# A change to a kernel

A Trainium2 kernel in raw Bass. Each change is traced through the code before it is run; then its result is given, and at the end why.

## The inputs

From the reference program:

~~~python
kernel_name = 'mk_recurrent_d2_jaxref_r8_415e50'
~~~

The reference program's inputs, by name, type and shape:

~~~text
L0_attn_x: float32 [8, 512, 128]
L0_attn_Wg: float32 [128, 128]
L0_attn_bg: float32 [128]
L0_attn_Wv: float32 [128, 128]
L0_attn_bv: float32 [128]
L0_attn_Wd: float32 [128, 128]
L0_attn_bd: float32 [128]
L0_ffn_macro_w: float32 [128, 4]
L0_ffn_micro_w: float32 [4, 128, 2]
L0_ffn_gate_w: float32 [8, 128, 256]
L0_ffn_up_w: float32 [8, 128, 256]
L0_ffn_down_w: float32 [8, 256, 128]
L1_attn_Wq: float32 [128, 128]
L1_attn_bq: float32 [128]
L1_attn_Wk: float32 [128, 128]
L1_attn_bk: float32 [128]
L1_attn_Wv: float32 [128, 128]
L1_attn_bv: float32 [128]
L1_attn_Wo: float32 [128, 128]
L1_attn_bo: float32 [128]
L1_ffn_gate_w: float32 [8, 128]
L1_ffn_w1: float32 [8, 128, 128]
L1_ffn_w2: float32 [8, 128, 128]
L1_ffn_w3: float32 [8, 128, 128]
L1_ffn_w1s: float32 [1, 128, 128]
L1_ffn_w2s: float32 [1, 128, 128]
L1_ffn_w3s: float32 [1, 128, 128]
~~~

## The kernel

This version passes the check below. Parts that the changes do not touch are left out, as marked.

~~~python
import math
from contextlib import ExitStack
import concourse.bass as bass
from concourse import mybir
ALU = mybir.AluOpType
ACT = mybir.ActivationFunctionType
AX_X = mybir.AxisListType.X
F32 = mybir.dt.float32
I32 = mybir.dt.int32
U32 = mybir.dt.uint32
F32R = mybir.dt.float32r
P = 128
SEQS = 8
TPS = 4
SEQ = TPS * P
TILES = SEQS * TPS
HALVES = 2
HT = TILES // HALVES
HSEQ = SEQS // HALVES
# ... lines 20 to 35 left out
FT1 = TOPK1 * HT + E1 - 1
QUAD = 4
QUADS = -(-FT1 // QUAD)
# ... lines 39 to 45 stand in the diff
MAGIC = float(1 << 23)
C_ID, C_LOWER, C_CAUSAL, C_ONES = (i * P for i in range(4))
C_FALL = C_CAUSAL + SEQ
# ... lines 49 to 54 left out
):
    ctx = ExitStack()
    with ctx:
        def sb(name, shape, dt=F32):
            return ctx.enter_context(nc.sbuf_tensor(name, shape, dt))
        def sem(name):
            return ctx.enter_context(nc.semaphore(name))
# ... lines 62 to 66 left out
        out_t = out.rearrange("b (t p) d -> b p t d", p=P)
# ... lines 68 to 71 left out
        ps = ctx.enter_context(nc.psum_tensor("ps", [P, 8, 512], F32))
# ... lines 73 to 81 left out
        a1w = sb("a1w", [P, 3 * P])
        a1b = sb("a1b", [P, 3])
        a1bn = sb("a1bn", [P, 2])
        a1b1 = sb("a1b1", [P, 2])
# ... lines 86 to 106 left out
            new = [sb(*b) for b in last]
            return old + (new[:-1] if short > 0 else new)
        xa = sb("xa", [P, TILES, P])
# ... lines 110 to 116 stand in the diff
        sT = sb("sT", [P, TILES, P])
        xn1T = sT[:, :, :].rearrange("p t d -> p (t d)")
        ya = xnT[:, :].rearrange("p (t d) -> p t d", d=P)
# ... lines 120 to 141 left out
        tg, tv, e_qk, gy = in_one_place(
# ... lines 143 to 150 left out
        mv1 = sb("mv1", [P, 2, TPS, 2])
        var1 = sb("var1", [P, 2, TPS])
        rstd1 = sb("rstd1", [P, 2, TPS])
        vo = sb("vo", [P, 2, TPS, P + 1])
        lg = sb("lg", [P, HALVES, HT, E1])
        e1 = sb("e1", [P, HT, E1])
        ahead = sb("ahead", [P, 2 * TPS, E1, E1])
# ... lines 158 to 161 left out
        den = sb("den", [P, TPS])
# ... lines 163 to 187 left out
        sorted1_sb = (sorted1_sb0, sorted1_sb1)
        xnb = (xnb0, sT[:, 0:HT, :])
        lgT, td, scan, rows1_0 = in_one_place(
            [[("lgT", [NR, 2, SEQ], F32), ("td", [P, 2, SEQ], F32), ("scan", [P, 2, SEQ], F32)]],
            [("rows1_0", [P, 24, P], F32)])
        LEFT = TILES - HT - GROUPS + 1
        def row1(h, t, pick_k):
            if h > 0:
                return rows1_1[:, TOPK1 * t + pick_k, :]
            if pick_k > 0:
                return rows1_0[:, t, :]
            return sorted_sb[:, SORTED + t, 0:P] if t < LEFT else rows1_0[:, HT + t - LEFT, :]
        names = """dummy_set warm consts_in attn0_in attn1_in experts0_in down0_in experts1_in zeroed zeroed1 zero_tile pool_const
            chain vars rstds normed turned xnT_ready routed lgT_ready lg_turned scored rows_ready
# ... lines 202 to 208 stand in the diff
            r_turned r_xT r_gu r_sg r_h r_hturned r_hT r_down r_y
            o_sum o_silu o_xo""".split()
        s = {n: sem(n) for n in names}
        x_in = [sem(f"x_in{q}") for q in range(SEQS)]
# ... lines 213 to 219 stand in the diff
        gathered1 = [sem(f"gathered1_{q}") for q in range(SEQS)]
        def wait(eng, name, value):
            if not (isinstance(value, int) and value <= 0):
                eng.wait_ge(s[name] if isinstance(name, str) else name, value)
        FREE = 16
        scattered = [sem(f"scattered{h}") for h in range(HALVES)]
        def seq_of(tiles, q):
# ... lines 227 to 232 stand in the diff
            return slice(CHUNK * c, min(CHUNK * (c + 1), FT1))
        def picks(k):
            h, j = divmod(k, HSEQ)
# ... lines 236 to 238 left out
        def _(sp):
            for q in range(SEQS):
                sp.dma_start(xa[:, TPS * q:TPS * (q + 1), :], x_t[q]).then_inc(x_in[q], 16)
                if q == 0:
                    sp.dma_start(cst[:, :], consts).then_inc(s["consts_in"], 16)
                    sp.dma_start(r0[:, :], router0).then_inc(s["consts_in"], 16)
            sp.dma_start(a0w[:, :], attn0_w).then_inc(s["attn0_in"], 16)
            sp.dma_start(a0b[:, :], attn0_b).then_inc(s["attn0_in"], 16)
            sp.wait_ge(s["zero_tile"], 1)
            sp.dma_start(sorted_rows.rearrange("(p n r) c -> p n (r c)", p=P, r=2),
                         zero_rows[:, :].unsqueeze(1).broadcast_to([P, SORTED // 2, 2 * ROW])).then_inc(s["zeroed"], 16)
            for to, src in ((a1w, attn1_w), (a1b, attn1_b), (wo, wo1), (bo, bo1)):
                sp.dma_start(to[:, :], src).then_inc(s["attn1_in"], 16)
            sp.dma_start(w0_raw[:, :], gate_up0).then_inc(s["experts0_in"], 16)
            sp.dma_start(w0d[:, :], down0).then_inc(s["down0_in"], 16)
            sp.dma_start(vg_w[:, P:P + E1], w13[:, (2 * E1 + 2) * P:]).then_inc(s["experts1_in"], 16)
# ... lines 255 to 259 left out
            sp.dma_start(w13_shared[:, :], w13[:, W13:W13 + 2 * P]).then_inc(s["experts1_in"], 16)
            sp.dma_start(w2s[:, :], w2).then_inc(s["experts1_in"], 16)
            for h in range(HALVES):
                sp.wait_ge(scattered[h], 16 * HT)
                n = slice(FT * h, FT * (h + 1))
                sp.dma_start(sorted_sb[:, n, :], rows_t[:, n, :]).then_inc(sorted_in[h], 16)
            sp.dma_start(sorted1_rows.rearrange("(p n r) c -> p n (r c)", p=P, r=2),
                         zero_rows[:, 0:2 * P].unsqueeze(1).broadcast_to([P, HALVES * FT1 // 2, 2 * P])).then_inc(s["zeroed1"], 16)
            for h in range(HALVES):
                sp.wait_ge(s["f_y"], FT * (h + 1))
                n = slice(FT * h, FT * (h + 1))
                sp.dma_start(y_t[:, n, :], sorted_sb[:, n, 0:P]).then_inc(y_stored[h], 16)
            sp.wait_ge(y_stored[1], 16)
            for h in range(HALVES):
                sp.wait_ge(scattered1[h], 16 * TOPK1 * HT)
                for c in range(CHUNKS):
                    n = chunk_tiles(c)
                    sp.dma_start(sorted1_sb[h][:, n, :],
                                 rows1_t[:, FT1 * h + n.start:FT1 * h + n.stop, :]).then_inc(sorted1_in[h][c], 16)
                for c in range(CHUNKS):
                    n = chunk_tiles(c)
                    sp.wait_ge(s["r_y"], QUADS * h + 2 * (c + 1))
                    sp.dma_start(y1_t[:, FT1 * h + n.start:FT1 * h + n.stop, :],
# ... lines 283 to 290 stand in the diff
        @block.gpsimd
        def _(pool):
            pool.memset(minus_half[:, :], -0.5).then_inc(s["pool_const"], 1)
            pool.memset(zero_rows[:, :], 0.0).then_inc(s["zero_tile"], 1)
            pool.memset(vo[:, :, :, P:P + 1], 1.0).then_inc(s["pool_const"], 1)
            pool.wait_ge(s["pool_const"], 2)
            for q in range(SEQS):
# ... lines 298 to 309 left out
            for g in range(GROUPS):
                pool.wait_ge(s["w0_rounded"], g + 1)
                c = slice(2 * GU0 * g, 2 * GU0 * (g + 1))
                pool.tensor_tensor(w0_rest[:, c], w0_raw[:, c], w0_round[:, c].bitcast(F32),
                                   ALU.subtract).then_inc(s["w0_split"], 1)
            def row_at_hand(n, par):
                wait(pool, "f_turned", n - 1)
                wait(pool, "f_w", n - 1)
# ... lines 318 to 324 left out
            pool.wait_ge(s["slots_ready"], HALVES)
            pool.wait_ge(s["rows_ready"], SEQS)
# ... lines 327 to 333 left out
            def gather(b):
                pool.wait_ge(y_stored[b // HSEQ], 16)
                for t in range(TPS * b, TPS * (b + 1)):
                    pool.indirect_dma_start(
                        ya[:, t, :], None, sorted_y[0:FT * P * (b // HSEQ + 1)],
                        bass.IndirectOffsetOnAxis(ap=slot[:, t:t + 1], axis=0)).then_inc(gathered[b], 16)
            def rstd_of(k):
                pool.wait_ge(s["c_var"], k + 1)
                pool.tensor_tensor(rstd1[:, k % 2, :], var1[:, k % 2, :], minus_half[:, 0:TPS],
                                   ALU.pow).then_inc(s["c_rstd"], 1)
            def scatter1(h, t, pick_k):
                pool.indirect_dma_start(
                    sorted1_rows, bass.IndirectOffsetOnAxis(ap=slot1[:, h, pick_k, t:t + 1], axis=0),
                    row1(h, t, pick_k), None).then_inc(scattered1[h], 16)
            def gather1(k, pick_k):
                h, j = divmod(k, HSEQ)
                for t in range(TPS):
                    pool.indirect_dma_start(
# ... lines 352 to 365 stand in the diff
            gather(7)
            pool.wait_ge(s["zeroed1"], 16)
            pool.wait_ge(s["slots1_ready"], 1)
            for j in range(HSEQ):
                pool.wait_ge(s["c_rows"], j + 1)
                for t in range(TPS * j, TPS * (j + 1)):
                    for pick_k in range(TOPK1):
                        scatter1(0, t, pick_k)
                    if t % 3 == 2 and t < 3 * HSEQ:
                        rstd_of(HSEQ + t // 3)
            pool.wait_ge(s["slots1_ready"], 2)
            for j in range(HSEQ):
                pool.wait_ge(s["c_rows"], HSEQ + j + 1)
# ... lines 379 to 387 left out
        def _(act):
            act.wait_ge(s["dummy_set"], 1)
            nc.scalar.activation(dummy[:, 1:2], dummy[:, 0:1], ACT.Silu).then_inc(s["warm"], 1)
            def xnT_out(h, j):
                act.wait_ge(s["turned"], HSEQ * h + j + 1)
                q = HSEQ * h + j
                nc.scalar.copy(xnT[:, q * SEQ:(q + 1) * SEQ], ps[:, j, :]).then_inc(s["xnT_ready"], 1)
# ... lines 395 to 415 left out
            def rec_tanh(q, par):
                act.wait_ge(s["rec_mm"], q + 1)
                wait(act, "rec_scan", q - 1)
# ... lines 419 to 422 left out
            def rec_out(q, par):
                act.wait_ge(s["rec_turned"], q + 1)
                nc.scalar.copy(seq_of(sT, q), ps[:, 6 + par, :].rearrange("p (t d) -> p t d", d=P)).then_inc(s["rec_out"], 1)
# ... lines 426 to 440 left out
            act.wait_ge(s["rows_ready"], SEQS)
# ... lines 442 to 446 left out
            def gate_silu(n, par):
                act.wait_ge(s["f_gate"], n + 1)
                wait(act, "f_h", n - 1)
# ... lines 450 to 464 left out
            def late_slot(n):
# ... lines 466 to 468 left out
                if n - 1 < SPLIT:
                    h0T_out(n - 1, 1 - n % 2)
                else:
                    h0T_late(n - 1)
                if n - 2 >= SPLIT:
# ... lines 474 to 480 stand in the diff
                act.wait_ge(s["c_turned"], k + 1)
                nc.scalar.copy(xn1T[:, SEQ * k:SEQ * (k + 1)], ps[:, 5, :]).then_inc(s["c_xT"], 1)
            def softmax_exp(h):
                act.wait_ge(s["c_lgm"], 2 * (h + 1))
                wait(act, "c_score", h)
                nc.scalar.activation(e1[:, :, :], lg[:, h, :, :], ACT.Exp).then_inc(s["c_exp"], 1)
            def scaled_rows(k):
                h, j = divmod(k, HSEQ)
                act.wait_ge(s["c_score"], h + 1)
                for t in range(TPS * j, TPS * (j + 1)):
                    nc.scalar.activation(row1(h, t, 1), row1(h, t, 0), ACT.Copy, scale=score[:, 1, t:t + 1])
                for t in range(TPS * j, TPS * (j + 1)):
                    last = nc.scalar.activation(row1(h, t, 0), row1(h, t, 0), ACT.Copy, scale=score[:, 0, t:t + 1])
                last.then_inc(s["c_rows"], 1)
            def qk_relu(k):
# ... lines 496 to 502 stand in the diff
                nc.scalar.activation(e_qk[:, :, :], e_qk[:, :, :], ACT.Exp, scale=-1.0).then_inc(s["c_expq"], 1)
            def shared_silu(k):
                act.wait_ge(s["c_sgate"], k + 1)
                wait(act, "c_hsh", k)
                nc.scalar.activation(hs[:, 0, :], ps[:, 3, :], ACT.Silu).then_inc(s["c_sgs"], 1)
            def shared_out(k):
                act.wait_ge(s["c_sy"], k + 1)
                nc.scalar.copy(seq_of(sT, k), ps[:, 3, :].rearrange("p (t d) -> p t d", d=P)).then_inc(s["c_ysh"], 1)
            sxT_out(0, 0)
            rec_out(SEQS - 2, 0)
            rec_out(SEQS - 1, 1)
            experts0_slot(0, 0, before=0)
            experts0_slot(1, 1)
            with act.Fori(1, SPLIT // 2 - 1) as i:
                experts0_slot(2 * i, 0)
# ... lines 518 to 563 stand in the diff
                w = P * len(quad_tiles(n % QUADS))
                nc.scalar.copy(xsT[:, n % 2, 0:w], ps[:, 6, 0:w]).then_inc(s["r_xT"], 1)
            def routed_silu(n):
# ... lines 567 to 573 stand in the diff
                act.wait_ge(s["r_hturned"], n + 1)
                wait(act, "r_down", n - 1)
                w = P * len(quad_tiles(n % QUADS))
                nc.scalar.copy(hrT[:, n % 2, 0:w], ps[:, 5, 0:w]).then_inc(s["r_hT"], 1)
            for h in range(HALVES):
                n0, n1 = QUADS * h, QUADS * (h + 1)
# ... lines 580 to 587 left out
            def final_silu(k):
                act.wait_ge(s["o_sum"], 2 * (k + 1))
# ... lines 590 to 600 stand in the diff
        def _(pe):
            pe.wait_ge(s["consts_in"], 32)
# ... lines 603 to 607 left out
            def route(h, j):
# ... lines 609 to 612 left out
                pe.matmul(ps[0:NR, 4 + j % 2, :], r0[:, :], xnT[:, q * SEQ:(q + 1) * SEQ],
# ... lines 614 to 646 left out
            def rec_project(q, par):
                wait(pe, "rec_act", q - 1)
# ... lines 649 to 659 left out
            pe.wait_ge(s["scored"], HALVES)
            pe.wait_ge(s["attn1_in"], 16 * 4)
            pe.wait_ge(s["bias1_ready"], 1)
# ... lines 663 to 670 left out
            pe.wait_ge(s["tot_out"], HALVES)
# ... lines 672 to 678 left out
            pe.wait_ge(s["group_ready"], HALVES)
# ... lines 680 to 702 left out
            def down(n, par):
                g = group_of(behind[par])
                pe.wait_ge(s["f_hTs"], n + 1)
                wait(pe, "f_y", n)
# ... lines 707 to 745 left out
            def turn_xn1(k):
                pe.wait_ge(s["c_xn"], k + 1)
                wait(pe, "c_lg", k)
                h, j = divmod(k, HSEQ)
                if h > 0:
                    pe.wait_ge(s["tot1_out"], h)
                for t in range(TPS):
                    last = pe.transpose(ps[:, 5, t * P:(t + 1) * P], row1(h, TPS * j + t, 0), ident)
                last.then_inc(s["c_turned"], 1)
            def logits(k):
                pe.wait_ge(s["c_xT"], k + 1)
                for t in range(TPS):
                    last = pe.matmul(ps[:, 5, t * E1:(t + 1) * E1], xn1T[:, SEQ * k + t * P:SEQ * k + (t + 1) * P],
                                     vg_w[:, P:P + E1], start=True, stop=True)
                last.then_inc(s["c_logit"], 1)
            def place1(h):
                pe.wait_ge(s["counted1"], h + 1)
                pe.wait_ge(s["c_lg"], HSEQ * (h + 1))
                pe.matmul(ps[:, 5, 0:E1], lower, cum1[:, :, HT - 1], start=True, stop=True)
                pe.matmul(ps[:, 5, E1:2 * E1], ones, cum1[:, :, HT - 1], start=True, stop=True).then_inc(s["placed1"], 1)
            pe.reg_load(at_hand[0], group[0:1, 0:1])
            pe.wait_ge(s["rec_out"], FREE + SEQS - 2)
            turn_rows(0, 0)
            rec_turn(SEQS - 2, 0)
            pe.wait_ge(s["rec_act"], SEQS)
            gate(0, 0)
            rec_turn(SEQS - 1, 1)
# ... lines 773 to 775 left out
            pe.wait_ge(s["rec_out"], FREE + SEQS)
            turn_rows(1, 1)
            experts0_slot(1, 1, before=1)
            with pe.Fori(1, SPLIT // 2 - 1) as i:
                experts0_slot(2 * i, 0)
                experts0_slot(2 * i + 1, 1)
            pe.wait_ge(sorted_in[1], 16)
            for n in range(SPLIT - 2, SORTED):
# ... lines 784 to 803 stand in the diff
                last.then_inc(s["c_v"], 1)
            def shared_in(k):
                xT = xn1T[:, SEQ * k:SEQ * (k + 1)]
# ... lines 807 to 827 stand in the diff
                pe.wait_ge(s["c_hsh"], k + 1)
                for t in range(TPS):
# ... lines 830 to 865 stand in the diff
                if q % 2 == 0:
                    pe.wait_ge(sorted1_in[h][q // 2], 16)
                wait(pe, "r_xT", n)
# ... lines 869 to 871 left out
            def gate_up(n):
                h, q = divmod(n, QUADS)
# ... lines 874 to 884 stand in the diff
                pe.wait_ge(s["r_h"], n + 1)
                wait(pe, "r_hT", n)
                for i, t in enumerate(quad_tiles(n % QUADS)):
                    last = pe.transpose(ps[:, 5, i * P:(i + 1) * P], hr[:, n % 2, i * P:(i + 1) * P], ident)
                last.then_inc(s["r_hturned"], 1)
            def routed_down(n):
                pe.wait_ge(s["r_hT"], n + 1)
                wait(pe, "r_y", n)
                for i, t in enumerate(quad_tiles(n % QUADS)):
                    e = pe.snap(of_tile[n % 3][i], min_val=0, max_val=(E1 - 1) * P)
                    last = pe.matmul(ps[:, 7, i * P:(i + 1) * P], hrT[:, n % 2, i * P:(i + 1) * P],
# ... lines 896 to 901 stand in the diff
                pe.wait_ge(s["experts_ready"], h + 1)
                turn_sorted(n0)
# ... lines 904 to 910 left out
                        turn_hidden(n - 1)
                routed_down(n1 - 2)
# ... lines 913 to 924 stand in the diff
            def link(ins):
                chain[0] += 1
# ... lines 927 to 930 left out
            def stats(q):
                tiles = range(TPS * q, TPS * (q + 1))
                dve.wait_ge(x_in[q], 16)
                for t in tiles:
                    last = nc.vector.bn_stats(st[:, t, :], xa[:, t, :])
# ... lines 936 to 1013 left out
            nc.vector.tensor_scalar(a0bh[:, :], a0b[:, :], 0.5, None, ALU.mult).then_inc(s["bias0_ready"], 1)
# ... lines 1015 to 1017 left out
            nc.vector.tensor_scalar(bv_cols[:, :], ones, a1b[:, 2:3], None, ALU.mult).then_inc(s["bias1_ready"], 1)
            def rec_scan(q, par):
                dve.wait_ge(s["rec_act"], q + 1)
                nc.vector.tensor_scalar(td[:, par, :], td[:, par, :], 0.499, 0.5, ALU.mult, ALU.add).then_inc(s["rec_x"], 1)
                nc.vector.scalar_tensor_tensor(tg[:, par, :], tg[:, par, :], 1.0, tv[:, par, :],
                                               ALU.add, ALU.mult).then_inc(s["rec_x"], 1)
                dve.wait_ge(s["rec_x"], 2 * q + 2)
                wait(dve, "rec_turned", q - 1)
                nc.vector.tensor_tensor_scan(scan[:, par, :], td[:, par, :], tg[:, par, :], 0.0,
                                             ALU.mult, ALU.add).then_inc(s["rec_scan"], 1)
# ... lines 1028 to 1041 left out
            def weights(n, par):
                dve.wait_ge(s["f_row"], n + 1)
                wait(dve, "f_h", n - 1)
                nc.vector.tensor_copy(sw[:, par, :], srow[:, par, P:ROW]).then_inc(s["f_w"], 1)
            def rest_of_rows(n, par):
                dve.wait_ge(s["f_xT"], n + 1)
                nc.vector.tensor_tensor(sx_rest[:, par, :], ps[:, 7, 0:P], sx_round[:, par, :].bitcast(F32),
                                        ALU.subtract).then_inc(s["f_xr"], 1)
            def hidden(n, par):
                dve.wait_ge(s["f_sg"], n + 1)
                wait(dve, "f_hT", n - 1)
# ... lines 1053 to 1069 left out
            def hidden_late(n):
                par = n % 2
                dve.wait_ge(s["f_sg"], n + 1)
                wait(dve, "f_hT", n - 1)
# ... lines 1074 to 1079 left out
            def late_slot(n):
                par = n % 2
                if n + 1 < SPLIT:
# ... lines 1083 to 1085 left out
                if n - 2 < SPLIT:
                    result(n - 2)
                if n < SPLIT:
                    hidden(n, par)
                else:
                    hidden_late(n)
# ... lines 1092 to 1097 stand in the diff
                    last = nc.vector.bn_stats(st1[:, k % 2, t, :], xa[:, TPS * k + t, :])
                link(last)
                for t in range(TPS):
                    last = nc.vector.bn_aggr(mv1[:, k % 2, t, :], st1[:, k % 2, t, :])
                link(last)
                nc.vector.tensor_scalar(var1[:, k % 2, :], mv1[:, k % 2, :, 1], LN_EPS, None, ALU.add).then_inc(s["c_var"], 1)
            def normalised(k):
                h, j = divmod(k, HSEQ)
                dve.wait_ge(s["c_rstd"], k + 1)
                for t in range(TPS):
                    last = nc.vector.tensor_scalar(row1(h, TPS * j + t, 0), xa[:, TPS * k + t, :], mv1[:, k % 2, t, 0:1],
                                                   rstd1[:, k % 2, t:t + 1], ALU.subtract, ALU.mult)
                last.then_inc(s["c_xn"], 1)
            def logits_out(k):
                h, j = divmod(k, HSEQ)
                dve.wait_ge(s["c_logit"], k + 1)
                nc.vector.tensor_copy(lg[:, h, TPS * j:TPS * (j + 1), :],
                                      ps[:, 5, 0:TPS * E1].rearrange("p (t e) -> p t e", e=E1)).then_inc(s["c_lg"], 1)
            def ranks(p):
                h, j = divmod(p, 2)
                n = 2 * TPS
                part = slice(n * j, n * (j + 1))
                lp = lg[:, h, part, :]
                dve.wait_ge(s["c_lg"], 2 * (p + 1))
                link(nc.vector.tensor_reduce(rm[:, :], lp, AX_X, ALU.max))
                nc.vector.tensor_tensor(lp, lp, rm[:, :].unsqueeze(2).broadcast_to([P, n, E1]),
                                        ALU.subtract).then_inc(s["c_lgm"], 1)
                pairs = [P, n, E1, E1]
                dve.wait_ge(s["c_lgm"], p + 1)
                link(nc.vector.tensor_tensor(ahead[:, :, :, :], lp.unsqueeze(2).broadcast_to(pairs),
                                             lp.unsqueeze(3).broadcast_to(pairs), ALU.subtract))
                flat = ahead[:, :, :, :].rearrange("p t e o -> p t (e o)")
                before = cst[:, C_BEFORE:CONSTS].unsqueeze(1).broadcast_to([P, n, E1 * E1])
                link(nc.vector.tensor_tensor(flat, flat, before, ALU.is_gt))
                link(nc.vector.tensor_reduce(rank[:, :, :], ahead[:, :, :, :], AX_X, ALU.add))
                nc.vector.tensor_scalar(sel1[:, part, :], rank[:, :, :], float(TOPK1), None, ALU.is_lt)
                for pick_k in range(TOPK1):
                    last = nc.vector.tensor_scalar(oh1[:, pick_k, part, :], rank[:, :, :], float(pick_k), None, ALU.is_equal)
                link(last)
# ... lines 1137 to 1142 left out
            def scores_of(h):
                dve.wait_ge(s["c_exp"], h + 1)
                wait(dve, "c_rows", HSEQ * h)
# ... lines 1146 to 1151 left out
                nc.vector.tensor_tensor(score[:, :, :], score[:, :, :], rs[:, :].unsqueeze(1).broadcast_to([P, TOPK1, HT]),
                                        ALU.mult).then_inc(s["c_score"], 1)
# ... lines 1154 to 1156 left out
            def slots1(h):
# ... lines 1158 to 1163 left out
                link(nc.vector.scalar_tensor_tensor(base1[:, :], base1[:, :], float(P), tot1[:, 0:E1], ALU.mult, ALU.add))
                link(nc.vector.tensor_scalar(base1[:, :], base1[:, :], float(h * FT1 * P - 1), None, ALU.add))
                link(nc.vector.tensor_tensor(where1[:, :, :], cum1[:, :, :],
                                             base1[:, :].unsqueeze(2).broadcast_to([P, E1, HT]), ALU.add))
                link(nc.vector.tensor_tensor(
                    found1[:, :, :, :], oh1[:, :, :, :],
                    where1[:, :, :].rearrange("p e t -> p t e").unsqueeze(1).broadcast_to([P, TOPK1, HT, E1]), ALU.mult))
                link(nc.vector.tensor_reduce(slot1_f[:, :, :], found1[:, :, :, :], AX_X, ALU.add))
                nc.vector.tensor_copy(slot1[:, h, :, :], slot1_f[:, :, :]).then_inc(s["slots1_ready"], 1)
                if h == 0:
                    link(nc.vector.tensor_tensor_scan(tile1[:, :], ones[0:1, 0:FT1], ones[0:1, 0:FT1], -1.0, ALU.mult, ALU.add))
                link(nc.vector.tensor_tensor(past1[:, :, :], tile1[:, :].unsqueeze(2).broadcast_to([1, FT1, E1 - 1]),
                                             ends1[0:1, 0:E1 - 1].unsqueeze(1).broadcast_to([1, FT1, E1 - 1]), ALU.is_ge))
# ... lines 1177 to 1183 stand in the diff
                nc.vector.tensor_tensor(vo[:, k % 2, :, 0:P], ps[:, 2, :].rearrange("p (t c) -> p t c", c=P),
                                        bv_wo[:, :].unsqueeze(1).broadcast_to([P, TPS, P]), ALU.add).then_inc(s["c_vo"], 1)
# ... lines 1186 to 1192 stand in the diff
                dve.wait_ge(s["c_sup"], k + 1)
# ... lines 1194 to 1221 stand in the diff
            def routed_out(n):
                h, q = divmod(n, QUADS)
                dve.wait_ge(s["r_down"], n + 1)
                tiles = quad_tiles(q)
                nc.vector.tensor_copy(sorted1_sb[h][:, tiles.start:tiles.stop, :],
                                      ps[:, 7, 0:P * len(tiles)].rearrange("p (t c) -> p t c", c=P)).then_inc(s["r_y"], 1)
            def total(k):
                dve.wait_ge(gathered1[k], 16 * TPS * TOPK1)
                dve.wait_ge(s["c_ysh"], k + 1)
                sums = fy[:, 2 * TPS * (k % 2):2 * TPS * (k % 2) + TPS, :]
                nc.vector.tensor_tensor(sums, seq_of(sT, k), picks(k)[:, 0], ALU.add).then_inc(s["o_sum"], 1)
                dve.wait_ge(s["o_sum"], 2 * k + 1)
                nc.vector.tensor_tensor(sums, sums, picks(k)[:, 1], ALU.add).then_inc(s["o_sum"], 1)
            def result1(k):
# ... lines 1236 to 1243 stand in the diff
            experts0_slot(0, 0, before=0)
            experts0_slot(1, 1, before=1)
            with dve.Fori(1, SPLIT // 2 - 1) as i:
                experts0_slot(2 * i, 0)
                experts0_slot(2 * i + 1, 1)
# ... lines 1249 to 1306 stand in the diff
                    routed_hidden(n)
                    if n > n0 + 1:
# ... lines 1309 to 1322 stand in the diff
                    result1(k - 1)
            result1(SEQS - 1)
# ... lines 1325 to 1374 left out
~~~

## The check

Each version is built for the chip and then run in the instruction-level simulator with its race detector on. The run must end, and the outputs must be finite and agree with the reference within bounds. A version can fail by a data race, a semaphore race, a deadlock, NaN or inf, wrong values, a read of memory that it has not written, or a refusal by the build. The simulator fills memory that was never written with NaN and refuses most reads of bytes that still belong to an earlier tile.

## Change 1, to the kernel above

~~~diff
--- before.py
+++ after.py
@@ -39,7 +39,8 @@
 CHUNK = 2 * QUAD
 CHUNKS = -(-FT1 // CHUNK)
 SPLIT = 20
-FRONT_AT = 26
+GATED_AT = (25, 27, 29, 31)
+TURNED_AT = (28, 30, 32, 34)
 LN_EPS = 1e-5
 TOPK_EPS = 1e-9
 ATT_EPS = 1e-6
@@ -110,7 +111,7 @@
         xnT = sb("xnT", [P, SEQS * SEQ])
         sorted_sb, sorted1_sb0, xo = in_one_place(
             [[("sorted_sb", [P, FT + TILES, ROW], F32)]],
-            [("sorted1_sb0", [P, FT1, P], F32), ("xo", [P, SEQ], F32)])
+            [("sorted1_sb0", [P, FT1, P], F32), ("xo", [P, 2, SEQ], F32)])
         rows = sorted_sb[:, FT:FT + TILES, :]
         slot = sb("slot", [P, TILES], U32)
         group = sb("group", [1, SORTED], I32)
@@ -202,7 +203,7 @@
             counted placed tot_out slots_ready group_ready bias0_ready bias1_ready
             rec_mm rec_act rec_x rec_scan rec_turned rec_out fused fused_out
             w0_rounded w0_split f_row f_turned f_w f_xT f_xr f_gate f_up f_sg f_h f_hT f_hTs f_down f_y
-            c_gy c_var c_rstd c_xn c_turned c_xT c_logit c_lg c_lgm c_exp c_score c_rows
+            c_gy c_var c_rstd c_xnp c_xn c_turned c_xT c_logit c_lg c_lgm c_exp c_score c_rows
             c_q c_k c_relu c_expq c_qkT c_v c_vo
             c_a c_at c_num c_s1 c_sgate c_sup c_sgs c_hsh c_sy c_ysh
             counted1 placed1 tot1_out slots1_ready experts_ready
@@ -213,7 +214,7 @@
         sorted_in = [sem(f"sorted_in{h}") for h in range(HALVES)]
         y_stored = [sem(f"y_stored{h}") for h in range(HALVES)]
         gathered = [sem(f"gathered{q}") for q in range(SEQS)]
-        o_stored = sem("o_stored")
+        o_stored = [sem(f"o_stored{par}") for par in range(2)]
         scattered1 = [sem(f"scattered1_{h}") for h in range(HALVES)]
         sorted1_in = [[sem(f"sorted1_in{h}_{c}") for c in range(CHUNKS)] for h in range(HALVES)]
         y1_stored = [sem(f"y1_stored{h}") for h in range(HALVES)]
@@ -227,6 +228,8 @@
             return tiles[:, bass.ds(q * TPS, TPS), :]
         def tile_at(tiles, n):
             return tiles[:, bass.ds(n, 1), :].rearrange("p o c -> p (o c)")
+        AT_BANK = (0, 6)
+        GU_BANK = (3, 0)
         def quad_tiles(q):
             return range(QUAD * q, min(QUAD * (q + 1), FT1))
         def chunk_tiles(c):
@@ -283,8 +286,9 @@
                                  sorted1_sb[h][:, n, :]).then_inc(y1_stored[h], 16)
             for k in range(SEQS):
                 sp.wait_ge(s["o_xo"], k + 1)
-                sp.dma_start(out_t[k], xo[:, :].rearrange("p (t d) -> p t d", d=P)).then_inc(o_stored, 16)
-            sp.wait_ge(o_stored, 16 * SEQS)
+                sp.dma_start(out_t[k], xo[:, k % 2, :].rearrange("p (t d) -> p t d", d=P)).then_inc(o_stored[k % 2], 16)
+            for par in range(2):
+                sp.wait_ge(o_stored[par], 16 * SEQS // 2)
             for h in range(HALVES):
                 sp.wait_ge(y_stored[h], 16)
                 sp.wait_ge(y1_stored[h], 16 * CHUNKS)
@@ -352,14 +356,21 @@
                         picks(k)[:, pick_k, t, :], None, sorted1_y[0:FT1 * P * (h + 1)],
                         bass.IndirectOffsetOnAxis(ap=slot1[:, h, pick_k, TPS * j + t:TPS * j + t + 1], axis=0),
                     ).then_inc(gathered1[k], 16)
+            def normalised(k):
+                rstd_of(k)
+                pool.wait_ge(s["c_rstd"], k + 1)
+                for t in range(TPS):
+                    last = pool.tensor_scalar(row1(0, TPS * k + t, 0), xa[:, TPS * k + t, :], mv1[:, k % 2, t, 0:1],
+                                              rstd1[:, k % 2, t:t + 1], ALU.subtract, ALU.mult)
+                last.then_inc(s["c_xn"], 1)
             gather(0)
             gather(1)
-            rstd_of(0)
             gather(2)
-            rstd_of(1)
+            normalised(0)
             gather(3)
-            rstd_of(2)
-            rstd_of(3)
+            normalised(1)
+            normalised(2)
+            normalised(3)
             gather(4)
             gather(5)
             gather(6)
@@ -474,7 +485,7 @@
                     result_late(n - 2)
             def gy_silu(k):
                 act.wait_ge(gathered[k], 16 * TPS)
-                wait(act, "c_xn", k - 1)
+                wait(act, "c_var", k - 1)
                 nc.scalar.activation(gy[:, k % 2, :].rearrange("p (t d) -> p t d", d=P), seq_of(ya, k),
                                      ACT.Silu).then_inc(s["c_gy"], 1)
             def xn1T_out(k):
@@ -496,7 +507,7 @@
                 for i, name in enumerate(("c_q", "c_k")):
                     act.wait_ge(s[name], k + 1)
                     wait(act, "c_qkT", 2 * k)
-                    nc.scalar.activation(e_qk[:, i, :], ps[:, i, :], ACT.Relu, bias=a1bn[:, i:i + 1],
+                    nc.scalar.activation(e_qk[:, i, :], ps[:, AT_BANK[k % 2] + i, :], ACT.Relu, bias=a1bn[:, i:i + 1],
                                          scale=-1.0).then_inc(s["c_relu"], 1)
             def qk_exp(k):
                 act.wait_ge(s["c_relu"], 2 * (k + 1))
@@ -518,46 +529,37 @@
                 experts0_slot(2 * i + 1, 1)
             for n in range(SPLIT - 2, SORTED):
                 late_slot(n)
-                k, step = divmod(n - FRONT_AT, 2)
-                if step == 0 and -1 <= k < HSEQ - 1:
-                    if k < 0:
-                        act.wait_ge(s["bias1_ready"], 1)
-                    gy_silu(k + 1)
-                if step == 0 and 1 <= k <= HSEQ:
-                    xn1T_out(k - 1)
+                if n == SPLIT:
+                    act.wait_ge(s["bias1_ready"], 1)
+                for k in range(HSEQ):
+                    if n == GATED_AT[k] - 1:
+                        gy_silu(k)
+                    if n == TURNED_AT[k]:
+                        xn1T_out(k)
             h0T_late(SORTED - 1)
             result_late(SORTED - 2)
             result_late(SORTED - 1)
             softmax_exp(0)
             for k in range(HSEQ):
                 scaled_rows(k)
-            qk_relu(0)
-            qk_exp(0)
-            shared_silu(0)
-            shared_out(0)
-            qk_relu(1)
-            qk_exp(1)
-            shared_silu(1)
-            gy_silu(4)
-            gy_silu(5)
-            shared_out(1)
-            qk_relu(2)
-            qk_exp(2)
-            shared_silu(2)
-            xn1T_out(4)
-            gy_silu(6)
-            shared_out(2)
-            xn1T_out(5)
-            qk_relu(3)
-            qk_exp(3)
-            shared_silu(3)
-            gy_silu(7)
-            xn1T_out(6)
-            shared_out(3)
-            xn1T_out(7)
+            def attention_step(k):
+                if k is not None:
+                    qk_relu(k)
+                    qk_exp(k)
+                    shared_silu(k)
+                    shared_out(k)
+            attention_step(0)
+            attention_step(1)
+            for k in range(HSEQ, SEQS):
+                gy_silu(k)
+                if k > HSEQ:
+                    xn1T_out(k - 1)
+            xn1T_out(SEQS - 1)
             softmax_exp(1)
+            attention_step(2)
             for k in range(HSEQ, SEQS):
                 scaled_rows(k)
+            attention_step(3)
             def xsT_out(n):
                 act.wait_ge(s["r_turned"], n + 1)
                 wait(act, "r_gu", n - 1)
@@ -567,7 +569,7 @@
                 act.wait_ge(s["r_gu"], n + 1)
                 wait(act, "r_h", n - 1)
                 m = len(quad_tiles(n % QUADS))
-                both = ps[:, 3:5, :].rearrange("p b (t c) -> p (b t) c", c=2 * P)
+                both = ps[:, GU_BANK[n % 2]:GU_BANK[n % 2] + 2, :].rearrange("p b (t c) -> p (b t) c", c=2 * P)
                 nc.scalar.activation(sgr[:, n % 2, 0:m * P].rearrange("p (t c) -> p t c", c=P), both[:, 0:m, 0:P],
                                      ACT.Silu).then_inc(s["r_sg"], 1)
             def hrT_out(n):
@@ -590,11 +592,10 @@
                 nc.scalar.activation(fy[:, 2 * TPS * (k % 2) + TPS:2 * TPS * (k % 2) + 2 * TPS, :],
                                      fy[:, 2 * TPS * (k % 2):2 * TPS * (k % 2) + TPS, :], ACT.Silu).then_inc(s["o_silu"], 1)
             for k in range(HSEQ, SEQS):
-                qk_relu(k)
-                qk_exp(k)
-                shared_silu(k)
-                shared_out(k)
-                final_silu(k - HSEQ)
+                attention_step(k)
+                if k > HSEQ:
+                    final_silu(k - HSEQ - 1)
+            final_silu(HSEQ - 1)
             for k in range(HSEQ, SEQS):
                 final_silu(k)
         @block.tensor
@@ -784,20 +785,22 @@
                 if n == SPLIT:
                     pe.wait_ge(s["experts1_in"], 16 * 7)
                 late_slot(n)
-                k, step = divmod(n - FRONT_AT - 2, 2)
-                if step == 0 and 0 <= k < HSEQ:
-                    turn_xn1(k)
-                if step == 1 and 0 <= k < HSEQ:
-                    logits(k)
+                for k in range(HSEQ):
+                    if n == TURNED_AT[k]:
+                        turn_xn1(k)
+                    if n == TURNED_AT[k] + 1:
+                        logits(k)
             down(SORTED - 2, 0)
             turn_h0_late(SORTED - 1)
             down(SORTED - 1, 1)
             pe.wait_ge(s["f_y"], SORTED)
             def attention_in(k):
-                wait(pe, "c_s1", k)
+                bank = AT_BANK[k % 2]
+                wait(pe, "c_s1", k - 1)
+                wait(pe, "c_at", TPS * (k - 1))
                 xT = xn1T[:, SEQ * k:SEQ * (k + 1)]
-                pe.matmul(ps[:, 0, :], a1w[:, 0:P], xT, start=True, stop=True).then_inc(s["c_q"], 1)
-                pe.matmul(ps[:, 1, :], a1w[:, P:2 * P], xT, start=True, stop=True).then_inc(s["c_k"], 1)
+                pe.matmul(ps[:, bank, :], a1w[:, 0:P], xT, start=True, stop=True).then_inc(s["c_q"], 1)
+                pe.matmul(ps[:, bank + 1, :], a1w[:, P:2 * P], xT, start=True, stop=True).then_inc(s["c_k"], 1)
                 for t in range(TPS):
                     last = pe.matmul(ps[:, 2, t * P:(t + 1) * P], xT[:, t * P:(t + 1) * P], vg_w[:, 0:P],
                                      start=True, stop=True)
@@ -807,21 +810,22 @@
                 wait(pe, "c_ysh", k)
                 pe.matmul(ps[:, 3, :], w13_shared[:, 0:P], xT, start=True, stop=True).then_inc(s["c_sgate"], 1)
                 pe.matmul(ps[:, 4, :], w13_shared[:, P:2 * P], xT, start=True, stop=True).then_inc(s["c_sup"], 1)
-            SCORE_BANK = (0, 1, 2, 2)
             SCORE_AT = (0, 0, 0, 2 * P)
-            def scores(k):
+            def scores(k, ahead=True):
                 pe.wait_ge(s["c_qkT"], 2 * (k + 1))
-                pe.wait_ge(s["c_vo"], k + 1)
                 for sr in range(TPS):
+                    if sr == 2:
+                        pe.wait_ge(s["c_vo"], k + 1 + ahead)
                     o = SCORE_AT[sr]
-                    pe.matmul(ps[:, SCORE_BANK[sr], o:o + SEQ - sr * P], kT[:, sr * P:(sr + 1) * P], qT[:, sr * P:SEQ],
+                    bank = AT_BANK[k % 2] + sr if sr < 2 else 2
+                    pe.matmul(ps[:, bank, o:o + SEQ - sr * P], kT[:, sr * P:(sr + 1) * P], qT[:, sr * P:SEQ],
                               start=True, stop=True).then_inc(s["c_a"], 1)
             def attend(k):
                 pe.wait_ge(s["c_at"], TPS * (k + 1))
                 for c in range(TPS):
                     o = (c % 2) * (P + 1)
                     for sr in range(c + 1):
-                        last = pe.matmul(ps[:, c // 2, o:o + P + 1], at[:, sr, c * P:(c + 1) * P], vo[:, k % 2, sr, :],
+                        last = pe.matmul(ps[:, AT_BANK[k % 2] + c // 2, o:o + P + 1], at[:, sr, c * P:(c + 1) * P], vo[:, k % 2, sr, :],
                                          start=(sr == 0), stop=(sr == c))
                 last.then_inc(s["c_num"], 1)
             def shared_down(k):
@@ -830,36 +834,29 @@
                     last = pe.matmul(ps[:, 3, t * P:(t + 1) * P], hs[:, 1, t * P:(t + 1) * P], w2s[:, E1 * P:(E1 + 1) * P],
                                      start=True, stop=True)
                 last.then_inc(s["c_sy"], 1)
-            attention_in(0)
-            shared_in(0)
-            place1(0)
-            scores(0)
-            shared_down(0)
-            attend(0)
-            attention_in(1)
-            shared_in(1)
-            scores(1)
-            shared_down(1)
+            def attention_start(k, half=None):
+                attention_in(k)
+                shared_in(k)
+                if half is not None:
+                    place1(half)
+                shared_down(k)
+            def attention_step(k):
+                attention_in(k + 1)
+                scores(k)
+                shared_in(k + 1)
+                attend(k)
+                shared_down(k + 1)
+            attention_start(0, half=0)
+            attention_step(0)
+            scores(1, ahead=False)
             attend(1)
-            attention_in(2)
-            shared_in(2)
-            turn_xn1(4)
-            scores(2)
-            logits(4)
-            shared_down(2)
-            turn_xn1(5)
-            attend(2)
-            logits(5)
-            attention_in(3)
-            shared_in(3)
-            turn_xn1(6)
-            scores(3)
-            logits(6)
-            shared_down(3)
-            turn_xn1(7)
+            for k in range(HSEQ, SEQS):
+                turn_xn1(k)
+                logits(k)
+            attention_start(2, half=1)
+            attention_step(2)
+            scores(3, ahead=False)
             attend(3)
-            logits(7)
-            place1(1)
             of_tile = [[pe.alloc_register(f"expert{i}_{t}") for t in range(QUAD)] for i in range(3)]
             def turn_sorted(n):
                 h, q = divmod(n, QUADS)
@@ -874,11 +871,11 @@
                 for i, t in enumerate(quad_tiles(q)):
                     pe.reg_load(of_tile[n % 3][i], expert[0:1, FT1 * h + t:FT1 * h + t + 1])
                 pe.wait_ge(s["r_xT"], n + 1)
-                wait(pe, "r_h", n)
+                wait(pe, "r_h", n - 1)
                 for i, t in enumerate(quad_tiles(q)):
                     e = pe.snap(of_tile[n % 3][i], min_val=0, max_val=(E1 - 1) * P)
                     o = (i % 2) * 2 * P
-                    last = pe.matmul(ps[:, 3 + i // 2, o:o + 2 * P], xsT[:, n % 2, i * P:(i + 1) * P],
+                    last = pe.matmul(ps[:, GU_BANK[n % 2] + i // 2, o:o + 2 * P], xsT[:, n % 2, i * P:(i + 1) * P],
                                      w13_sb[:, bass.ds(e * 2, 2 * P)], start=True, stop=True)
                 last.then_inc(s["r_gu"], 1)
             def turn_hidden(n):
@@ -896,6 +893,7 @@
                                      w2s[:, bass.ds(e, P)], start=True, stop=True)
                 last.then_inc(s["r_down"], 1)
             pe.wait_ge(s["c_ysh"], HSEQ)
+            pe.wait_ge(s["c_s1"], HSEQ)
             pe.wait_ge(s["tot1_out"], HALVES)
             for h in range(HALVES):
                 n0, n1 = QUADS * h, QUADS * (h + 1)
@@ -913,12 +911,13 @@
                 turn_hidden(n1 - 1)
                 routed_down(n1 - 1)
             pe.wait_ge(s["r_h"], HALVES * QUADS)
-            for k in range(HSEQ, SEQS):
-                attention_in(k)
-                shared_in(k)
-                scores(k)
-                shared_down(k)
-                attend(k)
+            pe.wait_ge(s["r_y"], HALVES * QUADS)
+            attention_start(4)
+            attention_step(4)
+            attention_step(5)
+            attention_step(6)
+            scores(7, ahead=False)
+            attend(7)
         @block.vector
         def _(dve):
             chain = [0]
@@ -1092,6 +1091,7 @@
             def gated(k):
                 dve.wait_ge(s["c_gy"], k + 1)
                 g3 = gy[:, k % 2, :].rearrange("p (t d) -> p t d", d=P)
+                wait(dve, "c_xn", k - 1)
                 link(nc.vector.tensor_tensor(g3, g3, seq_of(sT, k), ALU.mult))
                 link(nc.vector.scalar_tensor_tensor(seq_of(xa, k), g3, 0.5, seq_of(xa, k), ALU.mult, ALU.add))
                 for t in range(TPS):
@@ -1177,7 +1177,6 @@
                 link(nc.vector.tensor_reduce(expert_f[:, :], past1[:, :, :], AX_X, ALU.add))
                 link(nc.vector.tensor_scalar(expert_f[:, :], expert_f[:, :], float(P), None, ALU.mult))
                 nc.vector.tensor_copy(expert[:, FT1 * h:FT1 * (h + 1)], expert_f[:, :]).then_inc(s["experts_ready"], 1)
-            SCORE_BANK = (0, 1, 2, 2)
             SCORE_AT = (0, 0, 0, 2 * P)
             def values_out(k):
                 dve.wait_ge(s["c_v"], k + 1)
@@ -1186,7 +1185,7 @@
             def queries_keys(k):
                 dve.wait_ge(s["c_expq"], k + 1)
                 for i, to in enumerate((qT, kT)):
-                    nc.vector.scalar_tensor_tensor(to[:, :], ps[:, i, :], a1b1[:, i:i + 1], e_qk[:, i, :],
+                    nc.vector.scalar_tensor_tensor(to[:, :], ps[:, AT_BANK[k % 2] + i, :], a1b1[:, i:i + 1], e_qk[:, i, :],
                                                    ALU.add, ALU.max).then_inc(s["c_qkT"], 1)
             def shared_hidden(k):
                 dve.wait_ge(s["c_sgs"], k + 1)
@@ -1194,28 +1193,29 @@
                 nc.vector.tensor_tensor(hs[:, 1, :], hs[:, 0, :], ps[:, 4, :], ALU.mult).then_inc(s["c_hsh"], 1)
             def masked(k):
                 for sr in range(TPS):
-                    dve.wait_ge(s["c_a"], TPS * k + max(sr + 1, TPS if SCORE_BANK[sr] == 2 else 0))
+                    dve.wait_ge(s["c_a"], TPS * k + (sr + 1 if sr < 2 else TPS))
                     w, o = SEQ - sr * P, SCORE_AT[sr]
-                    nc.vector.tensor_tensor(at[:, sr, sr * P:SEQ], ps[:, SCORE_BANK[sr], o:o + w],
+                    bank = AT_BANK[k % 2] + sr if sr < 2 else 2
+                    nc.vector.tensor_tensor(at[:, sr, sr * P:SEQ], ps[:, bank, o:o + w],
                                             cst[:, C_CAUSAL:C_CAUSAL + w], ALU.mult).then_inc(s["c_at"], 1)
             def attention(k):
                 dve.wait_ge(s["c_num"], k + 1)
                 for i in range(2):
                     last = nc.vector.tensor_scalar(den[:, 2 * i:2 * i + 2],
-                                                   ps[:, i, 0:2 * (P + 1)].rearrange("p (t c) -> p t c", c=P + 1)[:, :, P],
+                                                   ps[:, AT_BANK[k % 2] + i, 0:2 * (P + 1)].rearrange("p (t c) -> p t c", c=P + 1)[:, :, P],
                                                    ATT_EPS, None, ALU.add)
                 link(last)
                 link(nc.vector.reciprocal(den[:, :], den[:, :]))
                 for c in range(TPS):
                     o = (c % 2) * (P + 1)
-                    last = nc.vector.scalar_tensor_tensor(ya[:, TPS * k + c, :], ps[:, c // 2, o:o + P], den[:, c:c + 1],
+                    last = nc.vector.scalar_tensor_tensor(ya[:, TPS * k + c, :], ps[:, AT_BANK[k % 2] + c // 2, o:o + P], den[:, c:c + 1],
                                                           bo[:, :], ALU.mult, ALU.add)
                 last.then_inc(s["c_s1"], 1)
             def routed_hidden(n):
                 dve.wait_ge(s["r_sg"], n + 1)
                 wait(dve, "r_hturned", n - 1)
                 m = len(quad_tiles(n % QUADS))
-                both = ps[:, 3:5, :].rearrange("p b (t c) -> p (b t) c", c=2 * P)
+                both = ps[:, GU_BANK[n % 2]:GU_BANK[n % 2] + 2, :].rearrange("p b (t c) -> p (b t) c", c=2 * P)
                 nc.vector.tensor_tensor(hr[:, n % 2, 0:m * P].rearrange("p (t c) -> p t c", c=P),
                                         sgr[:, n % 2, 0:m * P].rearrange("p (t c) -> p t c", c=P), both[:, 0:m, P:2 * P],
                                         ALU.mult).then_inc(s["r_h"], 1)
@@ -1236,8 +1236,8 @@
                 dve.wait_ge(s["o_silu"], k + 1)
                 g3 = fy[:, 2 * TPS * (k % 2) + TPS:2 * TPS * (k % 2) + 2 * TPS, :]
                 link(nc.vector.tensor_tensor(g3, g3, seq_of(ya, k), ALU.mult))
-                wait(dve, o_stored, 16 * k)
-                nc.vector.tensor_tensor(xo[:, :].rearrange("p (t d) -> p t d", d=P), g3, seq_of(xa, k),
+                wait(dve, o_stored[k % 2], 16 * (k // 2))
+                nc.vector.tensor_tensor(xo[:, k % 2, :].rearrange("p (t d) -> p t d", d=P), g3, seq_of(xa, k),
                                         ALU.add).then_inc(s["o_xo"], 1)
             weights(0, 0)
             rest_of_rows(0, 0)
@@ -1249,58 +1249,46 @@
             dve.wait_ge(sorted_in[1], 16)
             for n in range(SPLIT - 2, SORTED):
                 late_slot(n)
-                k, step = divmod(n - FRONT_AT, 2)
-                if step == 0 and 0 <= k < HSEQ:
-                    gated(k)
-                if step == 1 and 0 <= k < HSEQ:
-                    normalised(k)
-                if step == 0 and 2 <= k < HSEQ + 2:
-                    logits_out(k - 2)
-                if k == 4 and step == 1:
+                for k in range(HSEQ):
+                    if n == GATED_AT[k]:
+                        gated(k)
+                    if n == TURNED_AT[k] + 2:
+                        logits_out(k)
+                if n == TURNED_AT[1] + 3:
                     ranks(0)
             ranks(1)
             counts1(0)
             scores_of(0)
             totals1(0)
             slots1(0)
-            values_out(0)
-            queries_keys(0)
-            shared_hidden(0)
-            masked(0)
-            attention(0)
-            values_out(1)
-            queries_keys(1)
-            shared_hidden(1)
+            def attention_start(k):
+                values_out(k)
+                queries_keys(k)
+                shared_hidden(k)
+            def attention_step(k):
+                values_out(k + 1)
+                masked(k)
+                queries_keys(k + 1)
+                shared_hidden(k + 1)
+                attention(k)
+            attention_start(0)
+            attention_step(0)
             masked(1)
-            gated(4)
             attention(1)
-            gated(5)
-            normalised(4)
-            values_out(2)
-            queries_keys(2)
-            shared_hidden(2)
-            normalised(5)
-            masked(2)
-            logits_out(4)
-            gated(6)
-            attention(2)
-            logits_out(5)
-            ranks(2)
-            normalised(6)
-            gated(7)
-            values_out(3)
-            queries_keys(3)
-            shared_hidden(3)
-            normalised(7)
-            masked(3)
-            logits_out(6)
-            attention(3)
-            logits_out(7)
-            ranks(3)
+            for k in range(HSEQ, SEQS):
+                gated(k)
+                normalised(k)
+                logits_out(k)
+                if k % 2:
+                    ranks(k // 2)
             counts1(1)
             scores_of(1)
             totals1(1)
             slots1(1)
+            attention_start(2)
+            attention_step(2)
+            masked(3)
+            attention(3)
             for h in range(HALVES):
                 n0, n1 = QUADS * h, QUADS * (h + 1)
                 for n in range(n0, n1):
@@ -1309,14 +1297,17 @@
                         routed_out(n - 2)
                 routed_out(n1 - 2)
                 routed_out(n1 - 1)
-            for k in range(HSEQ, SEQS):
-                values_out(k)
-                queries_keys(k)
-                shared_hidden(k)
-                masked(k)
+            attention_start(4)
+            for k in range(HSEQ, SEQS - 1):
+                attention_step(k)
                 total(k - HSEQ)
-                attention(k)
-                result1(k - HSEQ)
+                if k > HSEQ:
+                    result1(k - HSEQ - 1)
+            masked(7)
+            result1(2)
+            total(3)
+            attention(7)
+            result1(3)
             for k in range(HSEQ, SEQS):
                 total(k)
                 if k > HSEQ:
~~~

### Trace

1. Hunks in the diff's order.
- Constants: `GATED_AT`, `TURNED_AT` replace `FRONT_AT`.
- `xo` grows to [P, 2, SEQ] inside `sorted_sb`'s place.
- Semaphores: `c_xnp` is new; `o_stored` becomes a pair.
- `AT_BANK = (0, 6)`, `GU_BANK = (3, 0)` choose PSUM banks by parity.
- SP: output store by parity of k.
- Pool: `normalised(0..3)` moves here.
- ACT: `gy_silu` waits `c_var`; banks and order change.
- PE: `attention_in`, `scores`, `attend` pipelined by one sequence; `gate_up` waits `r_h` n-1; two waits added around the routed phase.
- DVE: `gated` waits `c_xn`; attention reordered; `xo` by parity.

2. Does late-slot timing move? Old `gy_silu(0)` ran at n=24 (k=-1); new at 25-1=24. `turn_xn1` was 28,30,32,34 and `logits` one slot later; both stay. `xn1T_out` was 28..34, same. `logits_out` was 30..36, same. Only `gated` (26 to 25) and `ranks(0)` (35 to 33) come earlier. `ranks(0)` waits `c_lg` >= 2, and `logits_out(1)` is issued at 32, before it. `gated(0)` waits `c_gy` >= 1, which ACT issues at the end of slot 24; ACT's slot 24 cannot need DVE beyond slot 25, whose `late_slot` precedes `gated`. No cycle.

3. Pool `normalised`. It calls `rstd_of(k)`, which waits `c_var` k+1, then itself waits `c_rstd` k+1, so its own pow result has landed; `mv1` and `xa` were written before `c_var`. Operands are SBUF fp32 with two [P,1] scalars of one dtype; no PSUM. Slot reuse: `gated(2)` overwrites `st1`, `mv1` and `var1` slot 0; `wait(dve, "c_xn", k - 1)` asks 1, so `normalised(0)` is finished. `rstd_of(2)` waits `c_var` 3, which follows that. k=4 asks 3, so `normalised(2)` is over.

4. Are the bytes of `row1(0, t, 0)` free for Pool? They lie in `sorted_sb` past SORTED or in the old `lgT/td/scan` place. `c_var` comes from DVE in late slots, after `dve.wait_ge(sorted_in[1], 16)` and after the recurrence outputs. The order carries over to Pool.

5. Can `c_xn` be met by two engines' increments? Pool gives 1 to 4, DVE 5 to 8. DVE's `normalised(4)` waits `c_rstd` 5; Pool's `rstd_of(4)` follows `c_rows`, which follows `c_score`, the logits and all four `c_turned`, each after its `c_xn`. Ordered.

6. `gy` slot: `gy_silu(2)` waits `c_var` >= 1; `gated(0)` last reads gy[0] before the linked statistics and the `c_var` increment. Closed. For k=4..7, ACT issues `gy_silu(5)` before `xn1T_out(4)`. DVE's `logits_out(4)` needs the latter, while `gy_silu(5)` needs only `c_var` 4. It proceeds; likewise k=7, with `xn1T_out(7)` after the loop.

7. Banks 0/1 and 6/7. `attention_in(2)` into bank 0 waits `c_s1` >= 1: `attention(0)` has read it. `attention_in(1)` takes banks 6,7 after `pe.wait_ge(s["f_y"], SORTED)`, so the expert pipeline is spent. `scores(k)` overwrites q and k after `c_qkT` 2(k+1); `attend(k)` overwrites the scores after `c_at` 4(k+1).

8. Bank 2 is shared by V(k+1) and scores 2 and 3 of k. Could V(1) overwrite V(0) before it is read? `attention_in(1)` waits nothing numeric (0 and 0). But `shared_down(0)`, ahead of it on PE, waits `c_hsh` 1, and on DVE `values_out(0)` precedes `shared_hidden(0)`; the Trainium skill states VectorE's queue is strict FIFO. Then `scores(0)` at sr=2 waits `c_vo` 2, so V(1) is evacuated. V(2) comes after `attend(1)`, which waits `c_at` 8. V(6): `c_at` >= 20 covers `masked(4)`, the last scores in bank 2. `scores(7, ahead=False)` waits 8, reachable. No two engines meet there.

9. Single SBUF buffers. `queries_keys(k+1)` overwrites qT/kT after `masked(k)`, which waited `c_a` 4(k+1). `at` is rewritten by `masked(k+1)` after `attention(k)` waited `c_num` k+1. `vo[(k+1)%2]` was read by `attend(k-1)`, and `attention(k-1)` preceded. `hs[:, 1]` is rewritten after `shared_in(k+1)` waited `c_ysh` k+1.

10. Deadlock in a middle step, k=4. PE: `attention_in(5)`; `scores(4)` needs `queries_keys(4)` and `values_out(5)`; `shared_in(5)` needs ACT `shared_out(4)`, fed by `shared_down(4)` in the start; `attend(4)` needs `masked(4)`; `shared_down(5)` needs `shared_hidden(5)`. DVE runs `values_out(5)`, `masked(4)`, `queries_keys(5)`, `shared_hidden(5)`, `attention(4)`: each has its producer earlier. For the second half, ACT does `softmax_exp(1)`, `attention_step(2)`, then `scaled_rows(4..7)`. DVE's `totals1(1)` needs `place1(1)`, which PE issues after `shared_in(2)`, needing only `shared_out(1)`. No cycle.

11. xn1T shares sT with `shared_out(k)`. PE reads xn1T(k) in `attention_in(k)` and `shared_in(k)` before `shared_down(k)`, whose `c_sy` gates `shared_out(k)`. `gated(k)` reads sT(k) before `c_xn`, hence before `xn1T_out(k)`. Closed.

12. Routed banks. `gate_up(n)` uses 3,4 for even n and 0,1 for odd; waiting `r_h` n-1 frees the bank of n-2. Entry: `c_ysh` 4 frees 3,4; the new `c_s1` 4 frees 0,1,6,7; `tot1_out` frees 5. Exit: `r_h` all frees 0,1,3,4; `r_y` all frees 7; bank 6's reader precedes `r_gu`. ACT and DVE select the same `GU_BANK[n % 2]`.

13. Tail. `total(2)` rewrites fy slot 0 after `result1(0)`; `total(3)` after `result1(1)`; `total(4)` after `result1(2)`. ACT's `final_silu(0)` follows `attention_step(5)`, whose `shared_out(5)` is fed by PE step 4; DVE reaches `result1(0)` only after its step 5. `result1(2)` after `masked(7)` needs `final_silu(2)`, behind `shared_out(7)`, fed by PE step 6. All reachable. `xo`: k=2 waits `o_stored[0]` >= 16, k=7 waits 48; the end waits 64 each, four stores per parity.

14. `xo` gains 2 KiB within `sorted_sb`'s place, after `sorted1_sb0`; its writes come after the gathers of routed outputs, when the sorted rows are no longer read. `in_one_place` is partly left out, as are `picks` and the waits before `gather1`, which the diff does not touch. `c_xnp` is unused and harmless; one extra semaphore pair member is small.

15. No printed line leaves an access unordered. The riskiest new access is V(k+1) in bank 2 ahead of `scores(k)`, closed by `pe.wait_ge(s["c_vo"], k + 1 + ahead)` and `wait(pe, "c_at", TPS * (k - 1))`. The forecast is a pass, with remaining doubt in unseen aliasing.

Verdict before the run: it passes the check (chance of passing: 83 in 100).

### Result

The version passed the check.

## Why change 1 passed

A near version deadlocked:

~~~text
DeadlockException: Deadlock detected!
simulate(): machine quiescent with 48 timeline(s) still parked — deadlock:
  core 0 I-1291: parked on SemWait { wait: SyncWait { sync_type: semaphore, id: 166, ant_name: Some("c_q"), wait_mode: sem_ge_imm, wait_value: Some(2), wait_reg: None }, receive_overhead_ns: 4 }
  core 0 I-3548: parked on SemWait { wait: SyncWait { sync_type: semaphore, id: 174, ant_name: Some("c_at"), wait_mode: sem_ge_imm, wait_value: Some(4), wait_reg: None }, receive_overhead_ns: 29 }
[cut]
~~~

From that version to this one:

~~~diff
--- before.py
+++ after.py
@@ -798,5 +798,5 @@
                 bank = AT_BANK[k % 2]
                 wait(pe, "c_s1", k - 1)
-                wait(pe, "c_at", TPS * k)
+                wait(pe, "c_at", TPS * (k - 1))
                 xT = xn1T[:, SEQ * k:SEQ * (k + 1)]
                 pe.matmul(ps[:, bank, :], a1w[:, 0:P], xT, start=True, stop=True).then_inc(s["c_q"], 1)
~~~

The easiest place to break is bank 2, shared by V(k+1) and the last two score blocks, and the fragile line is `wait(pe, "c_at", TPS * (k - 1))` in `attention_in`. `attention_step(k)` on PE issues `attention_in(k + 1)` before `scores(k)`. For k = 0, `attention_in(1)` therefore waits for 0, which `wait` skips. `scores(0)` then runs and raises `c_a`, and `masked(0)` raises `c_at` to 4.

The near version had `wait(pe, "c_at", TPS * k)`, so `attention_in(1)` asked for 4. That value needs `masked(0)`, which needs `c_a` from `scores(0)`, queued behind the wait on PE. The message shows I-3548 parked on `c_at` >= 4, and I-1291 on `c_q` >= 2, the wait of `qk_relu(1)`, since the matmul raising `c_q` to 2 comes after the blocked wait. The message names no engines; the code assigns them.

The lower value still protects bank 2. `attention_in(6)` asks for 20, so `masked(4)` has read its scores. V(5) is evacuated because `scores(4)` waits `c_vo` >= 6 before its third block, and V(1) is ordered by `shared_down(0)`. The deciding rule comes from the code: a wait must not need work queued behind it on the same engine.

The trace in hindsight. The forecast was right. Step 8 decided it: it counted the waits of `attention_in(1)` as 0 and 0, and `c_at` >= 20 for V(6) as covering `masked(4)`, and step 15 named that same wait as one of its two closing lines; step 10 walked the queue order for k = 4.

Step 2, "Only gated (26 to 25) and ranks(0) (35 to 33) come earlier": ACT's `bias1_ready` wait also moves, from n = 24 to n = `SPLIT` = 20. Step 6, "`gy_silu(5)` needs only `c_var` 4": it also waits `gathered[5]` for 64. Neither changes the verdict.

Steps 4 and 14 lean on left-out lines for the reuse of `sorted_sb`, `in_one_place` and `picks`; the simulator's pass settles those doubts for the checker, not for a chip.

To carry over. When a software-pipelined step issues the next sequence's matmuls ahead of the current scores on one queue, check that each wait count needs only work already queued there, and that it still covers the last reader of the shared PSUM bank.
